# A change to a kernel

A Trainium2 kernel in Tile. Each change is traced through the code before it is run; then its result is given, and at the end why.

## The inputs

From the reference program:

~~~python
kernel_name = 'mk_conv_seq_d4_conv_nhwc64_106bd7'
~~~

The reference program's inputs, by name, type and shape:

~~~text
x: float32 [4, 64, 64, 64]
L0_conv_Wq: float32 [64, 64]
L0_conv_bq: float32 [64]
L0_conv_Wk: float32 [64, 64]
L0_conv_bk: float32 [64]
L0_conv_Wv: float32 [64, 64]
L0_conv_bv: float32 [64]
L0_conv_gamma: float32 [1]
L1_conv_ln1_g: float32 [64]
L1_conv_ln1_b: float32 [64]
L1_conv_pw1_w: float32 [64, 256]
L1_conv_pw1_b: float32 [256]
L1_conv_dw_w: float32 [3, 3, 1, 256]
L1_conv_dw_b: float32 [256]
L1_conv_sca_w: float32 [128, 128]
L1_conv_sca_b: float32 [128]
L1_conv_pw2_w: float32 [128, 64]
L1_conv_pw2_b: float32 [64]
L1_conv_beta: float32 [1, 1, 1, 64]
L1_conv_ln2_g: float32 [64]
L1_conv_ln2_b: float32 [64]
L1_conv_pw3_w: float32 [64, 256]
L1_conv_pw3_b: float32 [256]
L1_conv_pw4_w: float32 [128, 64]
L1_conv_pw4_b: float32 [64]
L1_conv_gamma: float32 [1, 1, 1, 64]
L3_conv_g_W: float32 [64, 32]
L3_conv_g_b: float32 [32]
L3_conv_phi_W: float32 [64, 32]
L3_conv_phi_b: float32 [32]
L3_conv_theta_W: float32 [64, 32]
L3_conv_theta_b: float32 [32]
L3_conv_w_W: float32 [32, 64]
L3_conv_w_b: float32 [64]
L3_conv_gamma: float32 [64]
L3_conv_beta: float32 [64]
~~~

## The kernel

This version passes the check below. Parts that the changes do not touch are left out, as marked.

~~~python
from contextlib import ExitStack
import concourse.bass as bass
import concourse.tile as tile
from concourse import mybir
from concourse.masks import make_identity
from concourse._compat import with_exitstack
F32 = mybir.dt.float32
AF = mybir.ActivationFunctionType
ALU = mybir.AluOpType
AX = mybir.AxisListType
PSUM = bass.MemoryType.PSUM
@with_exitstack
def general_path(ctx: ExitStack, tc: tile.TileContext, a: dict, out: bass.AP):
    nc = tc.nc
    B, H, W, C = a["x"].shape
    N = H * W
    assert (B, H, W, C) == (4, 64, 64, 64)
    EPS1, EPS3 = 1e-6, 1e-3
    const = ctx.enter_context(tc.tile_pool(name="const", bufs=1))
    keep = ctx.enter_context(tc.tile_pool(name="keep", bufs=1))
    big = ctx.enter_context(tc.tile_pool(name="big", bufs=3))
    xp = ctx.enter_context(tc.tile_pool(name="xp", bufs=3))
    wk = ctx.enter_context(tc.tile_pool(name="wk", bufs=8))
    vp = ctx.enter_context(tc.tile_pool(name="vp", bufs=1))
    sm = ctx.enter_context(tc.tile_pool(name="sm", bufs=3))
    pp = ctx.enter_context(tc.tile_pool(name="pp", bufs=2, space=PSUM))
    pa = ctx.enter_context(tc.tile_pool(name="pa", bufs=2, space=PSUM))
    def new_ps():
        return pp.tile([128, 1024], F32, tag="ps", name="ps")
    def new_acc():
        return pa.tile([128, 1024], F32, tag="acc", name="acc")
    def new_wk():
        return wk.tile([128, 1024], F32, tag="wk", name="wk")
    def new_big():
        return big.tile([128, 66 * 66], F32, tag="big", name="big")
    def new_x():
        return xp.tile([128, 32 * 65], F32, tag="x", name="x")[:, 0:2048]
    def new_xp():
        t = xp.tile([128, 32 * 65], F32, tag="x", name="x")
        return t.rearrange("p (w h) -> p w h", h=65)
    mm = nc.tensor.matmul
    act = nc.scalar.activation
    stt = nc.vector.scalar_tensor_tensor
    xr = keep.tile([128, 2, N], F32, name="xr")
    wy = keep.tile([128, 2, W, C], F32, name="wy")
# ... lines 46 to 50 left out
    ident = const.tile([128, 128], F32, name="ident")
    make_identity(nc, ident)
    jmat = const.tile([128, 128], F32, name="jmat")
# ... lines 54 to 56 left out
    cmat = const.tile([128, 128], F32, name="cmat")
    nc.vector.tensor_sub(cmat, ident, jmat)
    bnmat = const.tile([128, 128], F32, name="bnmat")
    nc.gpsimd.memset(bnmat, 1.0 / (B * N))
    ones = const.tile([128, 64], F32, name="ones")
    nc.gpsimd.memset(ones, 1.0)
    eps1 = const.tile([128, 1], F32, name="eps1")
    nc.gpsimd.memset(eps1, EPS1)
    eps3 = const.tile([128, 1], F32, name="eps3")
# ... lines 66 to 72 left out
    col, n_rows = {}, 0
    flat = {}
    for nm in names64 + names32 + names128:
# ... lines 76 to 81 left out
        col[nm] = n_rows
        n_rows += v.shape[0] // 128 if nm in names128 else 1
    rows = const.tile([n_rows, 128], F32, name="rows")
    nc.gpsimd.memset(rows, 0.0)
    for nm in names128:
# ... lines 87 to 90 left out
    for nm in names64 + names32:
# ... lines 92 to 97 left out
    vec = const.tile([128, n_rows], F32, name="vec")
    ps = new_ps()
# ... lines 100 to 104 left out
    def V(nm, i=0, lo=0, hi=128):
        k = col[nm] + i
        return vec[lo:hi, k : k + 1]
    gam0 = const.tile([128, 1], F32, name="gam0")
# ... lines 109 to 111 left out
    def bcast_rows(nm):
        n = a[nm].shape[0]
        t = const.tile([128, n], F32, name="bc_" + nm)
        nc.gpsimd.dma_start(
            out=t, in_=a[nm].rearrange("(o n) -> o n", o=1).to_broadcast([128, n])
        )
        return t
    bv = bcast_rows("L0_conv_bv")
# ... lines 120 to 123 left out
    def load2(nm):
        n = a[nm].shape[1]
        t = const.tile([128, n], F32, name="w_" + nm)
        for d in range(2):
            nc.gpsimd.dma_start(out=t[64 * d : 64 * d + 64, :], in_=a[nm])
        return t
    wv = load2("L0_conv_Wv")
    pw1 = load2("L1_conv_pw1_w")
    pw3 = load2("L1_conv_pw3_w")
    gw = load2("L3_conv_g_W")
    def doubled(nm):
        n = a[nm].shape[1]
        t = const.tile([128, 2, 64], F32, name="d_" + nm)
        if n < 64:
            nc.gpsimd.memset(t, 0.0)
        for d in range(2):
            for e in range(2):
                nc.gpsimd.dma_start(out=t[64 * d : 64 * d + 64, e, 0:n], in_=a[nm])
        return t.rearrange("p e n -> p (e n)")
    wq = doubled("L0_conv_Wq")
# ... lines 144 to 146 left out
    sca = const.tile([128, 128], F32, name="sca")
    nc.gpsimd.dma_start(out=sca, in_=a["L1_conv_sca_w"])
    pw2 = const.tile([128, C], F32, name="pw2")
    nc.gpsimd.dma_start(out=pw2, in_=a["L1_conv_pw2_w"])
    pw4 = const.tile([128, C], F32, name="pw4")
    nc.gpsimd.dma_start(out=pw4, in_=a["L1_conv_pw4_w"])
    www = const.tile([128, 65], F32, name="www")
# ... lines 154 to 157 left out
    diag = const.tile([128, 9, 128], F32, name="diag")
    for k in range(9):
        nc.vector.tensor_scalar_mul(diag[:, k, :], ident, V("L1_conv_dw_w", 2 * k))
    pwb = const.tile([128, 2, 2], F32, name="pwb")
    for i, (w_, sh, bi) in enumerate(
        ((pw1, "L1_conv_ln1_b", "L1_conv_pw1_b"), (pw3, "L1_conv_ln2_b", "L1_conv_pw3_b"))
    ):
        ps = new_ps()
# ... lines 166 to 168 left out
    resb = const.tile([128, 2], F32, name="resb")
    nc.vector.tensor_mul(resb[:, 0:1], V("L1_conv_pw2_b"), V("L1_conv_beta"))
    nc.vector.tensor_mul(resb[:, 1:2], V("L1_conv_pw4_b"), V("L1_conv_gamma"))
    def load_x(bp):
        xs = [new_x(), new_x()]
        for g in range(4):
            ps = new_ps()
            for i in range(8):
                nc.tensor.transpose(
                    ps[:, bass.ts(i, 128)], xr[:, bp, bass.ts(8 * g + i, 128)], ident
                )
            v = ps.rearrange("p (i b h) -> p i b h", i=8, b=2)
            for i, copy in enumerate((nc.vector.tensor_copy, nc.scalar.copy)):
                dst = xs[i][:, bass.ts(g, 512)].rearrange("p (i h) -> p i h", h=H)
                copy(dst, v[:, :, i, :])
        return xs
    def tok(x, s, j):
        if len(x.shape) == 3:
            return x[64 * s : 64 * s + 64, bass.ts(j, 8), 0:64]
        return x[64 * s : 64 * s + 64, bass.ts(j, 512)]
    def layer0(x):
# ... lines 190 to 196 left out
                nc.vector.tensor_scalar_add(q[:, cols], ps[:, 0:512], V("L0_conv_bq"))
                act(k[:, cols], ps[:, 512:1024], AF.Identity, bias=V("L0_conv_bk"))
        v = vp.tile([128, 32, C], F32, tag="v", name="v")
# ... lines 200 to 215 left out
        before = None
        for t in range(33):
            now = None
            if t < 32:
                e = [new_wk() for _ in range(4)]
                nmx = sm.tile([128, 4], F32, tag="nmx", name="nmx")
                sums = sm.tile([128, 4], F32, tag="sums", name="sums")
                vq = sm.tile([128, 4, C], F32, tag="vq", name="vq")
# ... lines 224 to 248 left out
            if now:
                nm = sm.tile([128, 1], F32, tag="nm", name="nm")
                nc.vector.tensor_reduce(nm, nmx, AX.X, ALU.min)
                wr = sm.tile([128, 4], F32, tag="wr", name="wr")
                act(wr, nmx, AF.Exp, bias=nm, scale=-1.0)
                tot = sm.tile([128, 1], F32, tag="tot", name="tot")
                prod = sm.tile([128, 4], F32, tag="prod", name="prod")
                stt(prod, sums, 1.0, wr, ALU.mult, ALU.mult, accum_out=tot)
                rec = sm.tile([128, 1], F32, tag="rec", name="rec")
# ... lines 258 to 288 left out
    def layer1(x):
# ... lines 290 to 316 left out
        ysum = sm.tile([128, 4], F32, tag="ysum", name="ysum")
# ... lines 318 to 347 left out
        ytot = sm.tile([128, 1], F32, tag="ytot", name="ytot")
        nc.vector.tensor_reduce(ytot, ysum, AX.X, ALU.add)
        ps = new_ps()
        mm(ps[:, 0:1], sca, ytot, start=True, stop=True)
        ch = sm.tile([128, 1], F32, tag="ch", name="ch")
        nc.vector.tensor_scalar(ch, ps[:, 0:1], 1.0 / N, V("L1_conv_sca_b"), ALU.mult, ALU.add)
        pw2s = sm.tile([128, C], F32, tag="pw2s", name="pw2s")
# ... lines 355 to 397 left out
    def neg_max(nmr, lhs, rhs, chunks):
        mx = sm.tile([128, 8, 4], F32, tag="mx", name="mx")
# ... lines 400 to 405 left out
        nm = sm.tile([128, 8], F32, tag="nm8", name="nm8")
        nc.vector.tensor_reduce(nm, mx, AX.X, ALU.max, negate=True)
        ps = new_ps()
        nc.tensor.transpose(ps[0:8, 0:128], nm, ident)
        nc.vector.tensor_copy(nmr, ps[0:8, 0:128])
    def layer2(x, b):
# ... lines 412 to 421 left out
        def maxima(ib):
            nmr = sm.tile([8, 128], F32, tag="nmr", name="nmr")
            neg_max(
                nmr,
                lambda r, ic: ko[0:64, bass.ts(ic, 128)],
                lambda r, jc: ko[0:64, bass.ts(jc, 512)],
                range(8 * ib, 8 * ib + 8),
            )
            nc.sync.dma_start(
                out=qm[64:65, bass.ts(ib, 1024)].rearrange("o (t n) -> o t n", t=8), in_=nmr
            )
# ... lines 433 to 480 left out
    def layer3(b):
# ... lines 482 to 502 left out
        gx = vp.tile([128, 32, 33], F32, tag="gx", name="gx")
# ... lines 504 to 519 left out
        def maxima(nb):
            nmr = sm.tile([8, 128], F32, tag="nmr", name="nmr")
# ... lines 522 to 534 left out
        for nb in range(4):
# ... lines 536 to 570 left out
            for r in range(2):
# ... lines 572 to 576 left out
                rec = sm.tile([128, 8], F32, tag="rec8", name="rec8")[p0 : p0 + 64, :]
# ... lines 578 to 584 left out
    xs = None
# ... lines 586 to 592 left out
    def channel_mean(src):
        ps = new_ps()
        for bp in range(2):
            part = sm.tile([128, C], F32, tag="part", name="part")
            nc.vector.tensor_reduce(part, src(bp).rearrange("p w c -> p c w"), AX.X, ALU.add)
            mm(ps[:, 0:C], bnmat, part, start=bp == 0, stop=bp == 1)
        return ps[:, 0:C]
    mean = const.tile([128, C], F32, name="mean")
    nc.vector.tensor_copy(mean, channel_mean(lambda bp: wy[:, bp]))
    def squares(bp):
        nc.vector.tensor_sub(wy[:, bp], wy[:, bp], mean.unsqueeze(1).to_broadcast([128, W, C]))
        t = new_big()[:, 0:N].rearrange("p (w c) -> p w c", c=C)
        act(t, wy[:, bp], AF.Square)
        return t
    scale = const.tile([128, C], F32, name="scale")
    act(scale, channel_mean(squares), AF.Sqrt, bias=eps3)
# ... lines 609 to 621 left out
LO, HI = 1e-26, 1e26
@with_exitstack
def fast_path(ctx: ExitStack, tc: tile.TileContext, a: dict, out: bass.AP, bad):
    nc = tc.nc
    B, H, W, C = a["x"].shape
    N = H * W
    assert (B, H, W, C) == (4, 64, 64, 64)
    EPS1, EPS3 = 1e-6, 1e-3
    const = ctx.enter_context(tc.tile_pool(name="const", bufs=1))
    keep = ctx.enter_context(tc.tile_pool(name="keep", bufs=1))
    big = ctx.enter_context(tc.tile_pool(name="big", bufs=5))
    ep = ctx.enter_context(tc.tile_pool(name="ep", bufs=6))
    tp = ctx.enter_context(tc.tile_pool(name="tp", bufs=2))
    xn = ctx.enter_context(tc.tile_pool(name="xn", bufs=1))
    sm = ctx.enter_context(tc.tile_pool(name="sm", bufs=2))
    pp = ctx.enter_context(tc.tile_pool(name="pp", bufs=3, space=PSUM))
    pa = ctx.enter_context(tc.tile_pool(name="pa", bufs=2, space=PSUM))
    PW = 65
    def new_ps(name="ps"):
        return pp.tile([128, 1024], F32, tag="ps", name=name)
    def new_acc(name="acc"):
        return pa.tile([128, 512], F32, tag="acc", name=name)
    def new_e(name="e"):
        return ep.tile([128, 2048], F32, tag="e", name=name)
    def new_t(name="t"):
        return tp.tile([128, 1024], F32, tag="t", name=name)
    def new_big(name):
        return big.tile([128, 4096], F32, tag="big", name=name)
    def new_pad(name="pad"):
        return big.tile([128, 66 * PW + 2], F32, tag="pad", name=name, bufs=1)
    mm = nc.tensor.matmul
    act = nc.scalar.activation
    stt = nc.vector.scalar_tensor_tensor
    X = keep.tile([128, B, 2048], F32, name="X")
    by_rows = "h (q p w) c -> p h q (w c)"
    rows_x = []
    for b in range(B):
        if b % 2 == 0:
            both = new_big("xr")
        t = both[:, bass.ts(b % 2, 2048)].rearrange("p (q n) -> p q n", n=128)
        src = a["x"][b].rearrange(by_rows, p=2, w=2)
        for g in range(2):
            for p in range(2):
                nc.sync.dma_start(
# ... lines 666 to 668 left out
    ident = const.tile([128, 128], F32, name="ident")
    make_identity(nc, ident)
    cmat = const.tile([128, 128], F32, name="cmat")
    nc.gpsimd.memset(cmat, 0.0)
    sel = new_t("sel")[:, 0:128]
    nc.gpsimd.memset(sel, 0.0)
    for s in range(2):
        nc.gpsimd.memset(cmat[64 * s : 64 * s + 64, 64 * s : 64 * s + 64], -1.0 / C)
        nc.gpsimd.memset(sel[64 * s : 64 * s + 64, s:128:32], 1.0)
    nc.vector.tensor_add(cmat, cmat, ident)
    jsel = const.tile([128, 32], F32, name="jsel")
    nc.vector.tensor_scalar_mul(jsel, sel[:, 0:32], 1.0 / C)
    bsel = const.tile([128, 128], F32, name="bsel")
    ps = new_ps()
    nc.tensor.transpose(ps[:, 0:128], sel, ident)
    nc.vector.tensor_copy(bsel, ps[:, 0:128])
    eps1 = const.tile([128, 1], F32, name="eps1")
    nc.gpsimd.memset(eps1, EPS1)
    eps3 = const.tile([128, 1], F32, name="eps3")
    nc.gpsimd.memset(eps3, EPS3)
    ones = const.tile([128, 64], F32, name="ones")
    nc.gpsimd.memset(ones, 1.0)
    def blocks(nm, weight, n_out, places, width):
        t = const.tile([128, width], F32, name=nm)
        nc.gpsimd.memset(t, 0.0)
        for s, o in places:
            nc.gpsimd.dma_start(out=t[64 * s : 64 * s + 64, o : o + n_out], in_=a[weight])
        return t
    wq = blocks("wq", "L0_conv_Wq", 64, [(s, 64 * e) for s in range(2) for e in range(2)], 128)
    wk = blocks("wk", "L0_conv_Wk", 64, [(0, 0), (1, 64)], 128)
    wv = blocks("wv", "L0_conv_Wv", 64, [(0, 0), (1, 64)], 128)
    names64 = [
        "L0_conv_bq", "L0_conv_bk", "L1_conv_ln1_g", "L1_conv_ln1_b", "L1_conv_pw2_b", "L1_conv_beta",
        "L1_conv_ln2_g", "L1_conv_ln2_b", "L1_conv_pw4_b", "L1_conv_gamma",
        "L3_conv_w_b", "L3_conv_gamma", "L3_conv_beta",
    ]
    names32 = ["L3_conv_theta_b", "L3_conv_phi_b"]
    names128 = ["L1_conv_pw1_b", "L1_conv_dw_b", "L1_conv_pw3_b", "L1_conv_sca_b", "L1_conv_dw_w"]
    col, n_rows = {}, 0
    flat = {}
    for nm in names64 + names32 + names128:
        v = a[nm]
        if len(v.shape) == 4:
            v = v.rearrange("x y z c -> (x y z c)")
        flat[nm] = v
        col[nm] = n_rows
        n_rows += v.shape[0] // 128 if nm in names128 else 1
    rows = new_t("rows")[0:n_rows, 0:128]
    for nm in names128:
        r = flat[nm].shape[0] // 128
        nc.scalar.dma_start(
            out=rows[col[nm] : col[nm] + r, :], in_=flat[nm].rearrange("(r c) -> r c", r=r)
        )
    for nm in names64 + names32:
        n = flat[nm].shape[0]
        nc.scalar.dma_start(
            out=rows[col[nm] : col[nm] + 1, :].rearrange("o (d n) -> o d n", n=n),
            in_=flat[nm].rearrange("(r d n) -> r d n", r=1, d=1).to_broadcast([1, 128 // n, n]),
        )
    vec = const.tile([128, n_rows], F32, name="vec")
    ps = new_ps()
    nc.tensor.transpose(ps[:, :n_rows], rows, ident[:n_rows, :n_rows])
    nc.vector.tensor_copy(vec, ps[:, :n_rows])
    def V(nm, i=0, lo=0, hi=128):
        k = col[nm] + i
        return vec[lo:hi, k : k + 1]
    gam0 = const.tile([128, 1], F32, name="gam0")
    nc.scalar.dma_start(
        out=gam0, in_=a["L0_conv_gamma"].rearrange("(o n) -> o n", o=1).to_broadcast([128, 1])
    )
    def bcast_rows(nm):
        n = a[nm].shape[0]
        t = const.tile([128, n], F32, name="bc_" + nm)
        nc.gpsimd.dma_start(
            out=t, in_=a[nm].rearrange("(o n) -> o n", o=1).to_broadcast([128, n])
        )
        return t
    bv = bcast_rows("L0_conv_bv")
    gb = bcast_rows("L3_conv_g_b")
    pw1 = blocks("pw1", "L1_conv_pw1_w", 256, [(0, 0), (1, 0)], 256)
    sca = const.tile([128, 128], F32, name="sca")
    nc.gpsimd.dma_start(out=sca, in_=a["L1_conv_sca_w"])
    pw2 = const.tile([128, C], F32, name="pw2")
    nc.gpsimd.dma_start(out=pw2, in_=a["L1_conv_pw2_w"])
    pw3 = blocks("pw3", "L1_conv_pw3_w", 256, [(0, 0), (1, 0)], 256)
    pw4 = const.tile([128, C], F32, name="pw4")
    nc.gpsimd.dma_start(out=pw4, in_=a["L1_conv_pw4_w"])
    thw = [
        blocks(f"thw{jj}", "L3_conv_theta_W", 32, [(s, 64 * s + 32 * jj) for s in range(2)], 128)
        for jj in range(2)
    ]
    phw = blocks("phw", "L3_conv_phi_W", 32, [(s, 32 * k) for s in range(2) for k in range(4)], 128)
    gw = blocks("gw", "L3_conv_g_W", 32, [(0, 0), (1, 32)], 64)
    wo = []
    for jj in range(2):
        t = const.tile([128, 128], F32, name=f"wo{jj}")
# ... lines 765 to 769 left out
    pwb = const.tile([128, 2, 2], F32, name="pwb")
    for i, (w_, sh, bi) in enumerate(
        ((pw1, "L1_conv_ln1_b", "L1_conv_pw1_b"), (pw3, "L1_conv_ln2_b", "L1_conv_pw3_b"))
    ):
        ps = new_ps()
        for r in range(2):
            mm(ps[:, r : r + 1], w_[0:64, bass.ts(r, 128)], V(sh, 0, 0, 64), start=True, stop=True)
        nc.vector.tensor_add(pwb[:, i, :], ps[:, 0:2], vec[:, col[bi] : col[bi] + 2])
    resb = const.tile([128, 2], F32, name="resb")
    nc.vector.tensor_mul(resb[:, 0:1], V("L1_conv_pw2_b"), V("L1_conv_beta"))
    nc.vector.tensor_mul(resb[:, 1:2], V("L1_conv_pw4_b"), V("L1_conv_gamma"))
    sums0 = const.tile([128, B, 32], F32, name="sums0")
    sums2 = const.tile([128, B, 32], F32, name="sums2")
    ext3 = const.tile([128, B, 2, 2], F32, name="ext3")
    bst = const.tile([128, B, 2, 2, 6], F32, name="bst")
    def load_x(b):
        for g in range(2):
            ps = new_ps()
            for i in range(8):
                nc.tensor.transpose(ps[:, bass.ts(i, 128)], rows_x[b][:, 8 * g + i, :], ident)
            (nc.vector.tensor_copy if g else nc.scalar.copy)(X[:, b, bass.ts(g, 1024)], ps)
            yield 3.0
    def tok(x, s, j):
        return x[64 * s : 64 * s + 64, bass.ts(j, 512)]
    items, due = [], {}
    def at(i, fn):
        due.setdefault(i, []).append(fn)
    class Lane:
        def __init__(self):
            self.now, self.next, self.gens = 0.0, 0.0, []
        def add(self, *gens):
            if not self.gens:
                self.next = self.now
            self.gens += gens
        def step(self):
            try:
                self.next = max(self.next, self.now - 8.0) + next(self.gens[0])
            except StopIteration:
                self.gens.pop(0)
        def tick(self, us):
            self.now += us
            while self.gens and self.next <= self.now:
                self.step()
        def drain(self):
            while self.gens:
                self.step()
    conv, misc = Lane(), Lane()
    class Image:
        pass
    im = [Image() for _ in range(B)]
    def project0(b):
        x, m = X[:, b], im[b]
        m.q, kv = new_big("q"), new_big("kv")
        m.k = kv[:, 0:2048]
        m.v = kv[:, 2048:4096].rearrange("p (t c) -> p t c", c=C)
        for j in range(4):
            ps = new_ps()
            for s in range(2):
                mm(
                    ps[:, bass.ts(s, 512)], wq[64 * s : 64 * s + 64, :], tok(x, s, j),
                    start=True, stop=True,
                )
            nc.vector.tensor_scalar_add(
                m.q[:, 0:N].rearrange("p (s n) -> p s n", s=2)[:, :, bass.ts(j, 512)],
                ps.rearrange("p (s n) -> p s n", s=2),
                V("L0_conv_bq"),
            )
            yield 3.0
        for j in range(2):
            ps = new_ps()
            for i in range(2):
                mm(ps[:, bass.ts(i, 512)], wk, x[:, bass.ts(2 * j + i, 512)], start=True, stop=True)
            act(m.k[:, bass.ts(j, 1024)], ps, AF.Identity, bias=V("L0_conv_bk"))
            yield 3.0
        for j in range(2):
            ps = new_ps()
            for i in range(8):
                mm(ps[:, bass.ts(i, 128)], x[:, bass.ts(8 * j + i, 128)], wv, start=True, stop=True)
            for s in range(2):
                nc.vector.tensor_add(
                    m.v[:, 16 * s + 8 * j : 16 * s + 8 * j + 8, :],
                    ps.rearrange("p (t s c) -> p t s c", s=2, c=C)[:, :, s, :],
                    bv.unsqueeze(1).to_broadcast([128, 8, C]),
                )
            yield 3.0
    def layer0(b):
        x, m, first = X[:, b], im[b], len(items)
        tiles = {}
        def scores(t):
            es = [new_e() for _ in range(2)]
            zs = sm.tile([128, 4], F32, tag="zs", name="zs", bufs=4)
            vq = sm.tile([128, C], F32, tag="vq", name="vq", bufs=4)
            for g in range(4):
                ps = new_ps()
                for r in range(2):
                    rows_ = slice(64 * r, 64 * r + 64)
                    mm(
                        ps[:, bass.ts(r, 512)], m.q[rows_, bass.ts(t, 128)],
                        m.k[rows_, bass.ts(g, 512)], start=True, stop=True,
                    )
                act(
                    es[g // 2][:, bass.ts(g % 2, 1024)], ps, AF.Exp, bias=SHIFT0,
                    accum_out=zs[:, g : g + 1],
                )
            tiles[t] = es, vq, zs
        def scale(t):
            es, vq, zs = tiles[t]
            tot = sums0[:, b, t : t + 1]
            nc.vector.tensor_reduce(tot, zs, AX.X, ALU.add)
            rec = sm.tile([128, 1], F32, tag="rec", name="rec")
            nc.vector.reciprocal(rec, tot)
            nc.vector.tensor_scalar_mul(vq, m.v[:, t, :], rec)
        def products(p, half):
            accs = [new_acc() for _ in range(2)]
            for t in (2 * p, 2 * p + 1):
                es, vq, _ = tiles[t]
                for g in range(2):
                    for r in range(2):
                        mm(
                            accs[g][64 * r : 64 * r + 64, :], vq,
                            es[half][:, 1024 * g + 512 * r : 1024 * g + 512 * r + 512],
                            start=t == 2 * p, stop=t == 2 * p + 1,
                        )
            for g in range(2):
                xs = x[:, bass.ts(2 * half + g, 512)]
                stt(xs, accs[g], gam0, xs, ALU.mult, ALU.add)
        for t in range(32):
            items.append((lambda t=t: scores(t), 3.6))
        for p in range(16):
            for half in range(2):
                at(first + 2 * p + 2 + half, lambda p=p, half=half: products(p, half))
        for t in range(32):
            at(first + t, lambda t=t: scale(t))
    def norm(x, g, y):
        var = None
        for jp in range(2):
            ps = new_ps()
            for i in range(2):
                mm(ps[:, bass.ts(i, 512)], cmat, x[:, bass.ts(2 * jp + i, 512)], start=True, stop=True)
            t = new_t()
            act(t, ps, AF.Square)
            nc.vector.tensor_copy(y[:, bass.ts(jp, 1024)], ps)
            yield 7.0
            if var is None:
                var = new_ps("var")
            for i in range(2):
                p = 32 * (2 * jp + i)
                mm(var[p : p + 32, 0:512], jsel, t[:, bass.ts(i, 512)], start=True, stop=True)
        t = new_t()
        act(t[:, 0:512], var[:, 0:512], AF.Sqrt, bias=eps1)
        nc.vector.reciprocal(t[:, 512:1024], t[:, 0:512])
        yield 10.0
# ... lines 922 to 932 left out
    def layer1(b):
        x = X[:, b]
        y = xn.tile([128, 2048], F32, tag="xn", name="xn")
        yield from norm(x, V("L1_conv_ln1_g"), y)
        yg = new_big("yg")[:, 0:N].rearrange("p (w h) -> p w h", h=H)
        ysum = sm.tile([128, 4], F32, tag="ysum", name="ysum")
# ... lines 939 to 976 left out
        ytot = sm.tile([128, 1], F32, tag="ytot", name="ytot")
        nc.vector.tensor_reduce(ytot, ysum, AX.X, ALU.add)
        yield 3.5
        ps = new_ps()
        mm(ps[:, 0:1], sca, ytot, start=True, stop=True)
        ch = sm.tile([128, 1], F32, tag="ch", name="ch")
        nc.vector.tensor_scalar(ch, ps[:, 0:1], 1.0 / N, V("L1_conv_sca_b"), ALU.mult, ALU.add)
        pw2s = sm.tile([128, C], F32, tag="pw2s", name="pw2s")
# ... lines 985 to 999 left out
        z = xn.tile([128, 2048], F32, tag="xn", name="xn")
# ... lines 1001 to 1021 left out
    def features2(b):
        x = X[:, b]
        im[b].ko = ko = new_big("ko")
        kv = ko[:, 0:N].rearrange("p (a e n) -> p a e n", e=2, n=128)
        for g in range(2):
            ps = new_ps()
            for i in range(8):
                nc.tensor.transpose(ps[:, bass.ts(i, 128)], x[:, bass.ts(8 * g + i, 128)], ident)
            for e in range(2):
                src = ps[64 * e : 64 * e + 64, :].rearrange("p (a n) -> p a n", n=128)
                for d, copy in enumerate((nc.vector.tensor_copy, nc.scalar.copy)):
                    copy(kv[64 * d : 64 * d + 64, bass.ts(g, 8), e, :], src)
            yield 7.0
    def layer2(b):
        x, m, first = X[:, b], im[b], len(items)
        xw = x.rearrange("p (w h) -> p w h", h=H)
        m.ph = None
        m.zs = sm.tile([128, 32, 4], F32, tag="zs2", name="zs2")
        es, acc = {}, {}
        quads = ((0, 0), (1, 0), (0, 1), (1, 1))
        def scores(n):
            ib = n // 8
            for jb in range(4 * (n % 8), 4 * (n % 8) + 4):
                ps = new_ps()
                for r, c in quads:
                    rows_ = slice(64 * r, 64 * r + 64)
                    mm(
                        ps[64 * c : 64 * c + 64, bass.ts(r, 512)],
                        m.ko[rows_, 128 * jb + 64 * c : 128 * jb + 64 * c + 64],
                        m.ko[rows_, bass.ts(2 * ib + r, 512)], start=True, stop=True,
                    )
                if jb % 2 == 0:
                    e = new_e()
                es[n, jb] = e[:, bass.ts(jb % 2, 1024)]
                act(es[n, jb], ps, AF.Exp, bias=SHIFT2, accum_out=m.zs[:, jb, ib : ib + 1])
# ... lines 1057 to 1072 left out
        def turn(ib):
            ps = new_ps()
            for i in range(4):
                nc.tensor.transpose(
                    ps[:, bass.ts(i, 128)], m.ph[:, 2048 + 128 * i : 2176 + 128 * i], ident
                )
            nc.vector.tensor_copy(
                m.ph[:, bass.ts(ib, 512)].rearrange("p (r q h) -> p q r h", r=2, q=4),
                ps[:, 0:512].rearrange("p (q r h) -> p q r h", q=4, r=2),
            )
# ... lines 1083 to 1087 left out
    def close2(b):
        x, m = X[:, b], im[b]
        nc.vector.tensor_reduce(sums2[:, b, :], m.zs, AX.X, ALU.add)
        rz = sm.tile([128, 32], F32, tag="rz2", name="rz2")
        nc.vector.reciprocal(rz, sums2[:, b, :])
        for i in range(4):
            d = m.ph[:, bass.ts(i, 512)].rearrange("p (w h) -> p w h", h=H)
            nc.vector.tensor_mul(d, d, rz[:, bass.ts(i, 8)].unsqueeze(2).to_broadcast([128, 8, H]))
            xs = x[:, bass.ts(i, 512)]
            nc.vector.tensor_add(xs, xs, m.ph[:, bass.ts(i, 512)])
            yield 2.0
    wys = {}
    def open3(b):
        x, m = X[:, b], im[b]
        m.tg = new_big("tg")
        m.th = m.tg[:, 0:1024]
        m.gx = m.tg[:, 1024:2048].rearrange("p (t d) -> p t d", d=32)
        ps = new_ps()
        for nb in range(2):
            for jj in range(2):
                mm(
                    ps[:, bass.ts(nb, 512)], thw[jj], x[:, bass.ts(2 * nb + jj, 512)],
                    start=jj == 0, stop=jj == 1,
                )
        nc.vector.tensor_scalar_add(m.th, ps, V("L3_conv_theta_b"))
        yield 3.5
        for j in range(4):
            ps = new_ps()
            for s in range(2):
                mm(
                    ps[:, bass.ts(s, 512)], phw[64 * s : 64 * s + 64, :], tok(x, s, j),
                    start=True, stop=True,
                )
            nc.vector.tensor_scalar_add(
                m.ph[:, 0:N].rearrange("p (s n) -> p s n", s=2)[:, :, bass.ts(j, 512)],
                ps.rearrange("p (s n) -> p s n", s=2), V("L3_conv_phi_b"),
            )
            yield 3.5
        ps = new_ps()
        for t in range(16):
            mm(ps[:, bass.ts(t, 64)], x[:, bass.ts(t, 128)], gw, start=True, stop=True)
        for s in range(2):
            nc.vector.tensor_add(
                m.gx[:, bass.ts(s, 16), :],
                ps.rearrange("p (t s d) -> p t s d", s=2, d=32)[:, :, s, :],
                gb.unsqueeze(1).to_broadcast([128, 16, 32]),
            )
        yield 3.5
    def layer3(b):
        m, first = im[b], len(items)
        es, st = {}, {}
        def scores(n):
            nb, mc = n // 32, n % 32
            e = es[n] = new_e()
            tiles = [new_ps(), new_ps()]
            for k in range(4):
                rows_ = slice(32 * k, 32 * k + 32)
                mm(
                    tiles[k // 2][:, bass.ts(k % 2, 512)], m.ph[rows_, bass.ts(mc, 128)],
                    m.th[rows_, bass.ts(nb, 512)], start=True, stop=True,
                )
            for kp in range(2):
                act(e[:, bass.ts(kp, 1024)], tiles[kp], AF.Exp)
# ... lines 1151 to 1175 left out
        def totals():
            z, yz = st["z"], st["yz"]
            for k in range(4):
                mm(
                    z[32 * k : 32 * k + 32, :], ones[:, 0:32], m.tg[:, 2048 + 512 * k : 2560 + 512 * k],
                    start=False, stop=True,
                )
            nc.scalar.copy(yz[:, 512:1024], z)
            nc.vector.reciprocal(yz[:, 512:1024], yz[:, 512:1024])
            nc.vector.tensor_mul(yz[:, 0:512], yz[:, 0:512], yz[:, 512:1024])
        def close(nb):
# ... lines 1187 to 1194 left out
            wy = wys[b][:, bass.ts(nb, 1024)]
            act(wy, ps, AF.Identity, bias=V("L3_conv_w_b"))
            for i in range(2):
                nc.vector.bn_stats(bst[:, b, nb, i, :], wy[:, bass.ts(i, 512)])
            for i, op in enumerate((ALU.max, ALU.min)):
                nc.vector.tensor_reduce(ext3[:, b, nb, i : i + 1], yz[:, 512:1024], AX.X, op)
        for n in range(64):
            items.append((lambda n=n: scores(n), 1.0))
            at(first + n + 2, lambda n=n: products(n))
            if n % 32 == 31:
                at(first + n + (2 if n == 63 and b < 2 else 4), totals)
                at(first + n + 8, lambda n=n: close(n // 32))
    conv_from, misc_from, misc_to = {}, {}, {}
    for b in range(B):
        if b:
            misc_to[len(items)] = True
        layer0(b)
        if b + 1 < B:
            gens = [load_x(i) for i in range(1, B)] if b == 0 else []
            misc_from[32 * b + 2 if b == 0 else 32 * b + 16] = gens + [project0(b + 1)]
        conv_from[32 * b + 34] = layer1(b)
    misc_from[112] = [features2(0)]
    for b in range(B):
        misc_to[len(items)] = True
        f = len(items)
        layer2(b)
        more = [features2(b + 1)] if b + 1 < B else []
        if b == 0:
            misc_from[f + 16] = more
        else:
            misc_from[f + 3] = [close2(b - 1), open3(b - 1)]
            misc_from[f + 22] = more
            misc_to[len(items)] = True
            layer3(b - 1)
    f = len(items)
    misc_from[f - 56] = [close2(B - 1), open3(B - 1)]
    misc_to[f] = True
    layer3(B - 1)
    for gen in (load_x(0), project0(0)):
        for _ in gen:
            pass
    def run():
        for i in range(max(max(due) + 1, len(items))):
            if i in misc_to:
                misc.drain()
            if i in misc_from:
                misc.add(*misc_from[i])
            if i in conv_from:
                conv.add(conv_from[i])
            us = 1.0
            if i < len(items):
                fn, us = items[i]
                fn()
            for lane in (conv, misc):
                lane.tick(us)
            for fn in due.get(i, []):
                fn()
            for lane in (conv, misc):
                lane.tick(us)
    with tc.manual_schedule(engines={mybir.EngineType.PE, mybir.EngineType.Activation, mybir.EngineType.DVE}):
        run()
    half = new_t("half")[:, 0:128]
    for i in range(2):
        nc.vector.tensor_scalar_mul(half[:, 64 * i : 64 * i + 64], ident[:, 0:64], 0.5)
    for i in range(2):
        cols = slice(64 * i, 64 * i + 64)
        stt(half[:, cols], ident[:, 64:128], 0.5, half[:, cols], ALU.mult, ALU.add)
    mv = sm.tile([128, 2], F32, tag="mv", name="mv")
    nc.vector.bn_aggr(mv, bst.rearrange("p b n i s -> p (b n i s)"))
    ps = new_ps()
    mm(ps[:, 0:1], half, mv[:, 0:1], start=True, stop=True)
    mean = sm.tile([128, 1], F32, tag="mean", name="mean")
    nc.vector.tensor_copy(mean, ps[:, 0:1])
    dm = sm.tile([128, 1], F32, tag="dm", name="dm")
# ... lines 1269 to 1272 left out
    scale = sm.tile([128, 1], F32, tag="scale", name="scale")
# ... lines 1274 to 1276 left out
    shift = sm.tile([128, 1], F32, tag="shift", name="shift")
# ... lines 1278 to 1305 left out
    good = sm.tile([128, 3], F32, tag="good", name="good")
# ... lines 1307 to 1313 left out
    ps = new_ps()
    mm(ps[0:1, 0:3], ones[:, 0:1], good, start=True, stop=True)
    cnt = sm.tile([1, 1], F32, tag="cnt", name="cnt")
# ... lines 1317 to 1319 left out
def conv_seq_kernel(ctx: ExitStack, tc: tile.TileContext, a: dict, out: bass.AP):
    nc = tc.nc
    flag = ctx.enter_context(tc.tile_pool(name="flag", bufs=1))
    bad = flag.tile([1, 1], mybir.dt.int32, name="bad")
    fast_path(tc, a, out, bad)
    n_bad = nc.values_load(bad[0:1, 0:1], min_val=0, max_val=1 << 20)
    with tc.If(n_bad > 0):
        general_path(tc, a, out)
_INS = [
# ... lines 1329 to 1335 left out
_OUTS = [((4, 64, 64, 64), "float32")]
def kernel(**inputs):
# ... lines 1338 to 1344 left out
    for name in _INS:
        v = _np.ascontiguousarray(inputs[name])
        arrays[f"in_{name}_dram"] = v
        args[name] = nc.dram_tensor(
            f"in_{name}_dram", v.shape, _mybir.dt.from_np(v.dtype), kind="ExternalInput"
        ).ap()
    outs = [
        nc.dram_tensor(f"out_{i}_dram", shape, _mybir.dt.from_np(_np.dtype(dtype)), kind="ExternalOutput").ap()
        for i, (shape, dtype) in enumerate(_OUTS)
# ... lines 1354 to 1359 left out
~~~

## The check

Each version is built for the chip and then run in the instruction-level simulator with its race detector on. The run must end, and the outputs must be finite and agree with the reference within bounds. A version can fail by a data race, a semaphore race, a deadlock, NaN or inf, wrong values, a read of memory that it has not written, or a refusal by the build. The simulator fills memory that was never written with NaN and refuses most reads of bytes that still belong to an earlier tile. Tile gives a tile its slot at its first write; tiles of one tag take their slots in the order in which the code first writes them, while other ready work may be reordered; a deadlock over slots is found when the kernel is built.

## Change 1, to the kernel above

~~~diff
--- before.py
+++ after.py
@@ -655,50 +655,46 @@
     X = keep.tile([128, B, 2048], F32, name="X")
     by_rows = "h (q p w) c -> p h q (w c)"
     rows_x = []
-    for b in range(B):
+    def fetch_x(b, queues):
         if b % 2 == 0:
-            both = new_big("xr")
-        t = both[:, bass.ts(b % 2, 2048)].rearrange("p (q n) -> p q n", n=128)
+            fetch_x.both = new_big("xr")
+        t = fetch_x.both[:, bass.ts(b % 2, 2048)].rearrange("p (q n) -> p q n", n=128)
         src = a["x"][b].rearrange(by_rows, p=2, w=2)
         for g in range(2):
             for p in range(2):
-                nc.sync.dma_start(
+                queues[g].dma_start(
                     out=t[64 * p : 64 * p + 64, bass.ts(g, 8)], in_=src[p, :, bass.ts(g, 8)]
                 )
         rows_x.append(t)
+    qk = const.tile([64, 128], F32, name="qk")
+    nc.scalar.dma_start(out=qk[:, 0:64], in_=a["L0_conv_Wq"])
+    nc.scalar.dma_start(out=qk[:, 64:128], in_=a["L0_conv_Wk"])
+    bq = const.tile([64, 1], F32, name="bq")
+    nc.scalar.dma_start(out=bq, in_=a["L0_conv_bq"].rearrange("(n o) -> n o", o=1))
+    fetch_x(0, (nc.sync, nc.scalar))
+    gam0 = const.tile([128, 1], F32, name="gam0")
+    nc.sync.dma_start(
+        out=gam0, in_=a["L0_conv_gamma"].rearrange("(o n) -> o n", o=1).to_broadcast([128, 1])
+    )
     ident = const.tile([128, 128], F32, name="ident")
     make_identity(nc, ident)
-    cmat = const.tile([128, 128], F32, name="cmat")
-    nc.gpsimd.memset(cmat, 0.0)
-    sel = new_t("sel")[:, 0:128]
-    nc.gpsimd.memset(sel, 0.0)
-    for s in range(2):
-        nc.gpsimd.memset(cmat[64 * s : 64 * s + 64, 64 * s : 64 * s + 64], -1.0 / C)
-        nc.gpsimd.memset(sel[64 * s : 64 * s + 64, s:128:32], 1.0)
-    nc.vector.tensor_add(cmat, cmat, ident)
-    jsel = const.tile([128, 32], F32, name="jsel")
-    nc.vector.tensor_scalar_mul(jsel, sel[:, 0:32], 1.0 / C)
-    bsel = const.tile([128, 128], F32, name="bsel")
-    ps = new_ps()
-    nc.tensor.transpose(ps[:, 0:128], sel, ident)
-    nc.vector.tensor_copy(bsel, ps[:, 0:128])
-    eps1 = const.tile([128, 1], F32, name="eps1")
-    nc.gpsimd.memset(eps1, EPS1)
-    eps3 = const.tile([128, 1], F32, name="eps3")
-    nc.gpsimd.memset(eps3, EPS3)
-    ones = const.tile([128, 64], F32, name="ones")
-    nc.gpsimd.memset(ones, 1.0)
     def blocks(nm, weight, n_out, places, width):
         t = const.tile([128, width], F32, name=nm)
         nc.gpsimd.memset(t, 0.0)
         for s, o in places:
             nc.gpsimd.dma_start(out=t[64 * s : 64 * s + 64, o : o + n_out], in_=a[weight])
         return t
-    wq = blocks("wq", "L0_conv_Wq", 64, [(s, 64 * e) for s in range(2) for e in range(2)], 128)
-    wk = blocks("wk", "L0_conv_Wk", 64, [(0, 0), (1, 64)], 128)
     wv = blocks("wv", "L0_conv_Wv", 64, [(0, 0), (1, 64)], 128)
+    def bcast_rows(nm):
+        n = a[nm].shape[0]
+        t = const.tile([128, n], F32, name="bc_" + nm)
+        nc.gpsimd.dma_start(
+            out=t, in_=a[nm].rearrange("(o n) -> o n", o=1).to_broadcast([128, n])
+        )
+        return t
+    bv = bcast_rows("L0_conv_bv")
     names64 = [
-        "L0_conv_bq", "L0_conv_bk", "L1_conv_ln1_g", "L1_conv_ln1_b", "L1_conv_pw2_b", "L1_conv_beta",
+        "L1_conv_ln1_g", "L1_conv_ln1_b", "L1_conv_pw2_b", "L1_conv_beta",
         "L1_conv_ln2_g", "L1_conv_ln2_b", "L1_conv_pw4_b", "L1_conv_gamma",
         "L3_conv_w_b", "L3_conv_gamma", "L3_conv_beta",
     ]
@@ -716,34 +712,21 @@
     rows = new_t("rows")[0:n_rows, 0:128]
     for nm in names128:
         r = flat[nm].shape[0] // 128
-        nc.scalar.dma_start(
+        nc.sync.dma_start(
             out=rows[col[nm] : col[nm] + r, :], in_=flat[nm].rearrange("(r c) -> r c", r=r)
         )
     for nm in names64 + names32:
         n = flat[nm].shape[0]
-        nc.scalar.dma_start(
+        nc.sync.dma_start(
             out=rows[col[nm] : col[nm] + 1, :].rearrange("o (d n) -> o d n", n=n),
             in_=flat[nm].rearrange("(r d n) -> r d n", r=1, d=1).to_broadcast([1, 128 // n, n]),
         )
     vec = const.tile([128, n_rows], F32, name="vec")
-    ps = new_ps()
-    nc.tensor.transpose(ps[:, :n_rows], rows, ident[:n_rows, :n_rows])
-    nc.vector.tensor_copy(vec, ps[:, :n_rows])
+    for b in range(1, B):
+        fetch_x(b, (nc.sync, nc.sync))
     def V(nm, i=0, lo=0, hi=128):
         k = col[nm] + i
         return vec[lo:hi, k : k + 1]
-    gam0 = const.tile([128, 1], F32, name="gam0")
-    nc.scalar.dma_start(
-        out=gam0, in_=a["L0_conv_gamma"].rearrange("(o n) -> o n", o=1).to_broadcast([128, 1])
-    )
-    def bcast_rows(nm):
-        n = a[nm].shape[0]
-        t = const.tile([128, n], F32, name="bc_" + nm)
-        nc.gpsimd.dma_start(
-            out=t, in_=a[nm].rearrange("(o n) -> o n", o=1).to_broadcast([128, n])
-        )
-        return t
-    bv = bcast_rows("L0_conv_bv")
     gb = bcast_rows("L3_conv_g_b")
     pw1 = blocks("pw1", "L1_conv_pw1_w", 256, [(0, 0), (1, 0)], 256)
     sca = const.tile([128, 128], F32, name="sca")
@@ -767,17 +750,63 @@
             p = 64 * s + 32 * jj
             nc.gpsimd.dma_start(out=t[p : p + 32, 64 * s : 64 * s + 64], in_=a["L3_conv_w_W"])
         wo.append(t)
+    wq = const.tile([128, 128], F32, name="wq")
+    bqk = const.tile([128, 1], F32, name="bqk")
+    cmat = const.tile([128, 128], F32, name="cmat")
+    nc.gpsimd.memset(cmat, 0.0)
+    sel = new_t("sel")[:, 0:128]
+    nc.gpsimd.memset(sel, 0.0)
+    for s in range(2):
+        nc.gpsimd.memset(cmat[64 * s : 64 * s + 64, 64 * s : 64 * s + 64], -1.0 / C)
+        nc.gpsimd.memset(sel[64 * s : 64 * s + 64, s:128:32], 1.0)
+    jsel = const.tile([128, 32], F32, name="jsel")
+    bsel = const.tile([128, 128], F32, name="bsel")
+    eps1 = const.tile([128, 1], F32, name="eps1")
+    nc.gpsimd.memset(eps1, EPS1)
+    eps3 = const.tile([128, 1], F32, name="eps3")
+    nc.gpsimd.memset(eps3, EPS3)
+    ones = const.tile([128, 64], F32, name="ones")
+    nc.gpsimd.memset(ones, 1.0)
     pwb = const.tile([128, 2, 2], F32, name="pwb")
-    for i, (w_, sh, bi) in enumerate(
-        ((pw1, "L1_conv_ln1_b", "L1_conv_pw1_b"), (pw3, "L1_conv_ln2_b", "L1_conv_pw3_b"))
-    ):
+    resb = const.tile([128, 2], F32, name="resb")
+    def fold_qk():
         ps = new_ps()
-        for r in range(2):
-            mm(ps[:, r : r + 1], w_[0:64, bass.ts(r, 128)], V(sh, 0, 0, 64), start=True, stop=True)
-        nc.vector.tensor_add(pwb[:, i, :], ps[:, 0:2], vec[:, col[bi] : col[bi] + 2])
-    resb = const.tile([128, 2], F32, name="resb")
-    nc.vector.tensor_mul(resb[:, 0:1], V("L1_conv_pw2_b"), V("L1_conv_beta"))
-    nc.vector.tensor_mul(resb[:, 1:2], V("L1_conv_pw4_b"), V("L1_conv_gamma"))
+        for i in range(2):
+            nc.tensor.transpose(ps[0:64, bass.ts(i, 64)], qk[:, bass.ts(i, 64)], ident[0:64, 0:64])
+        t = new_t("qkt")[0:64, 0:256]
+        nc.vector.tensor_copy(
+            t.rearrange("p (i d n) -> p i d n", i=2, d=2),
+            ps[0:64, 0:128].rearrange("p (i n) -> p i n", i=2).unsqueeze(2).to_broadcast([64, 2, 2, 64]),
+        )
+        ps = new_ps()
+        mm(ps[:, 0:128], t[:, 0:128], t[:, 128:256], start=True, stop=True)
+        mm(ps[:, 512:513], t[:, 128:256], bq, start=True, stop=True)
+        nc.vector.tensor_copy(wq, ps[:, 0:128])
+        nc.vector.tensor_copy(bqk, ps[:, 512:513])
+    def setup():
+        nc.vector.tensor_add(cmat, cmat, ident)
+        nc.vector.tensor_scalar_mul(jsel, sel[:, 0:32], 1.0 / C)
+        ps = new_ps()
+        nc.tensor.transpose(ps[:, 0:128], sel, ident)
+        nc.tensor.transpose(ps[:, 512 : 512 + n_rows], rows, ident[:n_rows, :n_rows])
+        nc.vector.tensor_copy(bsel, ps[:, 0:128])
+        nc.vector.tensor_copy(vec, ps[:, 512 : 512 + n_rows])
+        yield 5.0
+        ps = new_ps()
+        for i, (w_, sh, bi) in enumerate(
+            ((pw1, "L1_conv_ln1_b", "L1_conv_pw1_b"), (pw3, "L1_conv_ln2_b", "L1_conv_pw3_b"))
+        ):
+            for r in range(2):
+                mm(
+                    ps[:, 2 * i + r : 2 * i + r + 1], w_[0:64, bass.ts(r, 128)], V(sh, 0, 0, 64),
+                    start=True, stop=True,
+                )
+            nc.vector.tensor_add(
+                pwb[:, i, :], ps[:, 2 * i : 2 * i + 2], vec[:, col[bi] : col[bi] + 2]
+            )
+        nc.vector.tensor_mul(resb[:, 0:1], V("L1_conv_pw2_b"), V("L1_conv_beta"))
+        nc.vector.tensor_mul(resb[:, 1:2], V("L1_conv_pw4_b"), V("L1_conv_gamma"))
+        yield 3.0
     sums0 = const.tile([128, B, 32], F32, name="sums0")
     sums2 = const.tile([128, B, 32], F32, name="sums2")
     ext3 = const.tile([128, B, 2, 2], F32, name="ext3")
@@ -819,39 +848,31 @@
     im = [Image() for _ in range(B)]
     def project0(b):
         x, m = X[:, b], im[b]
-        m.q, kv = new_big("q"), new_big("kv")
-        m.k = kv[:, 0:2048]
-        m.v = kv[:, 2048:4096].rearrange("p (t c) -> p t c", c=C)
-        for j in range(4):
-            ps = new_ps()
-            for s in range(2):
-                mm(
-                    ps[:, bass.ts(s, 512)], wq[64 * s : 64 * s + 64, :], tok(x, s, j),
-                    start=True, stop=True,
-                )
-            nc.vector.tensor_scalar_add(
-                m.q[:, 0:N].rearrange("p (s n) -> p s n", s=2)[:, :, bass.ts(j, 512)],
-                ps.rearrange("p (s n) -> p s n", s=2),
-                V("L0_conv_bq"),
-            )
-            yield 3.0
-        for j in range(2):
-            ps = new_ps()
-            for i in range(2):
-                mm(ps[:, bass.ts(i, 512)], wk, x[:, bass.ts(2 * j + i, 512)], start=True, stop=True)
-            act(m.k[:, bass.ts(j, 1024)], ps, AF.Identity, bias=V("L0_conv_bk"))
-            yield 3.0
-        for j in range(2):
-            ps = new_ps()
-            for i in range(8):
-                mm(ps[:, bass.ts(i, 128)], x[:, bass.ts(8 * j + i, 128)], wv, start=True, stop=True)
-            for s in range(2):
-                nc.vector.tensor_add(
-                    m.v[:, 16 * s + 8 * j : 16 * s + 8 * j + 8, :],
-                    ps.rearrange("p (t s c) -> p t s c", s=2, c=C)[:, :, s, :],
-                    bv.unsqueeze(1).to_broadcast([128, 8, C]),
-                )
-            yield 3.0
+        m.q, yv = new_big("q"), new_big("yv")
+        m.y = yv[:, 0:2048]
+        m.v = yv[:, 2048:4096].rearrange("p (t c) -> p t c", c=C)
+        for j, w in ((0, "q"), (0, "v"), (1, "q"), (2, "q"), (1, "v"), (3, "q")):
+            ps = new_ps()
+            if w == "q":
+                for s in range(2):
+                    mm(
+                        ps[:, bass.ts(s, 512)], wq[64 * s : 64 * s + 64, :], tok(x, s, j),
+                        start=True, stop=True,
+                    )
+                nc.vector.tensor_scalar_add(
+                    m.q[:, 0:N].rearrange("p (s n) -> p s n", s=2)[:, :, bass.ts(j, 512)],
+                    ps.rearrange("p (s n) -> p s n", s=2), bqk,
+                )
+            else:
+                for i in range(8):
+                    mm(ps[:, bass.ts(i, 128)], x[:, bass.ts(8 * j + i, 128)], wv, start=True, stop=True)
+                for s in range(2):
+                    nc.vector.tensor_add(
+                        m.v[:, 16 * s + 8 * j : 16 * s + 8 * j + 8, :],
+                        ps.rearrange("p (t s c) -> p t s c", s=2, c=C)[:, :, s, :],
+                        bv.unsqueeze(1).to_broadcast([128, 8, C]),
+                    )
+            yield 3.4
     def layer0(b):
         x, m, first = X[:, b], im[b], len(items)
         tiles = {}
@@ -865,7 +886,7 @@
                     rows_ = slice(64 * r, 64 * r + 64)
                     mm(
                         ps[:, bass.ts(r, 512)], m.q[rows_, bass.ts(t, 128)],
-                        m.k[rows_, bass.ts(g, 512)], start=True, stop=True,
+                        x[rows_, bass.ts(g, 512)], start=True, stop=True,
                     )
                 act(
                     es[g // 2][:, bass.ts(g % 2, 1024)], ps, AF.Exp, bias=SHIFT0,
@@ -891,8 +912,11 @@
                             start=t == 2 * p, stop=t == 2 * p + 1,
                         )
             for g in range(2):
-                xs = x[:, bass.ts(2 * half + g, 512)]
-                stt(xs, accs[g], gam0, xs, ALU.mult, ALU.add)
+                cols = bass.ts(2 * half + g, 512)
+                stt(
+                    (x if p == 15 else m.y)[:, cols], accs[g], gam0,
+                    (m.y if p else x)[:, cols], ALU.mult, ALU.add,
+                )
         for t in range(32):
             items.append((lambda t=t: scores(t), 3.6))
         for p in range(16):
@@ -1211,7 +1235,7 @@
         layer0(b)
         if b + 1 < B:
             gens = [load_x(i) for i in range(1, B)] if b == 0 else []
-            misc_from[32 * b + 2 if b == 0 else 32 * b + 16] = gens + [project0(b + 1)]
+            misc_from[32 * b + 16] = gens + [project0(b + 1)]
         conv_from[32 * b + 34] = layer1(b)
     misc_from[112] = [features2(0)]
     for b in range(B):
@@ -1230,10 +1254,14 @@
     misc_from[f - 56] = [close2(B - 1), open3(B - 1)]
     misc_to[f] = True
     layer3(B - 1)
-    for gen in (load_x(0), project0(0)):
-        for _ in gen:
+    def run():
+        fold_qk()
+        for _ in load_x(0):
             pass
-    def run():
+        first = project0(0)
+        next(first)
+        misc.add(first)
+        conv_from[3] = setup()
         for i in range(max(max(due) + 1, len(items))):
             if i in misc_to:
                 misc.drain()
~~~

### Trace

1. The diff, hunk by hunk.
- Loads: the loop becomes `fetch_x(b, queues)`, tag "big". New `qk` [64,128] and `bq` [64,1] on the scalar queue. `gam0` moves to sync, image 0 is fetched early and images 1 to 3 after `vec`. The early `cmat`, `sel`, `bsel`, eps and `ones` block and the old `wq`/`wk` go.
- Names: `L0_conv_bq` and `L0_conv_bk` leave `names64`. `rows = new_t("rows")` (tag "t") is now filled by sync DMAs, and its transpose goes.
- After `wo`: `wq`, `bqk`, `cmat`, `sel = new_t("sel")` (tag "t"), memsets and `pwb`/`resb` tiles. New `fold_qk()` uses `new_t("qkt")` (tag "t") and two "ps" tiles. New generator `setup()` holds the removed PE and DVE work.
- `project0`: no k, `m.y` in its place, `bqk` as bias, new order.
- `layer0`: keys are `x`. `products` accumulates into `m.y` and writes `x` at p = 15.
- Schedule: `misc_from[32 * b + 16]` for every b. `run()` starts with `fold_qk()`, `load_x(0)`, one step of `project0(0)`, then `conv_from[3] = setup()`.

2. `fetch_x`. b = 0 sets `fetch_x.both`, b = 1 uses its upper half, b = 2 takes a new tile, b = 3 its upper half. Two "big" tiles are used, as before. The attribute exists before b = 1 reads it. HWDGE DMAs from SP and ACT into disjoint halves need no mutual order. Closed.

3. Does folding the weights preserve the scores? `t[:, 0:128]` is Wq transposed, twice side by side, and `t[:, 128:256]` is Wk transposed, likewise. The product is out[m,n] = sum over d of Wq[m,d]·Wk[n,d] on 128 by 128. With `wq[64s:64s+64]` as stationary, q'[n] = sum over m of M[m,n]·x[m], and its dot product with the raw key column gives the bilinear term. `bqk` = Wk·bq supplies the query bias term. The key bias adds a value that depends only on the query, which the division by `tot` cancels. Values are sound in exact arithmetic. Both matmul operands are SBUF at partition 0, and outputs at columns 0 and 512 of a [128,1024] fp32 tile lie in separate banks. Legal.

4. `products` and `x`. Is `x` overwritten while scores still read it? For b = 0, p = 0 reads `x` and writes `m.y`; p = 7 reads and writes `m.y`; p = 15 reads `m.y` and writes `x`. The p = 15 calls are due at first + 32 and first + 33, while scores(31) is issued at first + 31. Tile tracks the write after the read. Closed.

5. "big" slots, five. xr(0,1), xr(2,3), q0 and yv0 take four. q1 takes the fifth, and yv1 needs the first xr, whose last readers are in `load_x(1)`, earlier in the same lane. Closed.

6. First reads of `vec`, `bsel`, `jsel`. `setup()` is added at i = 3, and layer1(0) joins the same conv lane at i = 34, behind it. `project0` now uses `bqk`, written by `fold_qk`. The names removed from `names64` have no printed fast-path reader through `V` left. Closed on the printed lines; `layer1` and `norm` are partly left out.

7. Tag "t". The pool is `tp = ctx.enter_context(tc.tile_pool(name="tp", bufs=2))`, and `new_t` gives no other `bufs`, so there are two slots. First writes in code order are:
- `rows`, by sync DMAs: slot 0.
- `sel`, by `nc.gpsimd.memset(sel, 0.0)`: slot 1.
- `qkt`, by `nc.vector.tensor_copy(t.rearrange(...), ...)` in `fold_qk`: needs a slot that `rows` or `sel` has released.

When is either released? The readers of `rows` are now only `nc.tensor.transpose(ps[:, 512 : 512 + n_rows], rows, ...)` in `setup()`. The readers of `sel` are `tensor_scalar_mul(jsel, sel[:, 0:32], ...)` and `nc.tensor.transpose(ps[:, 0:128], sel, ident)`, also in `setup()`.

8. Could those readers run ahead of `qkt`'s write? `run()` is called inside `tc.manual_schedule(engines={PE, Activation, DVE})`, which puts those three engines' instructions in the order the code issues them. In that order `fold_qk()` comes first, then `load_x(0)`, the first step of `project0(0)`, items 0 to 3, and only then, at i = 3, the first step of `setup()`.

On DVE, the `qkt` copy stands ahead of the `jsel` multiply. On PE, `mm(ps[:, 0:128], t[:, 0:128], t[:, 128:256], ...)` stands ahead of both transposes and needs the copy's data.

9. The cycle by hand. The DVE copy waits for slot 0 or 1. Slot 0 needs the PE transpose of `rows`. That transpose is behind the fold matmul on PE, and the fold matmul needs the DVE copy. Slot 1 needs the DVE `jsel` multiply, which is behind the copy itself, and the PE transpose of `sel`, behind the same matmul.

Neither slot can come free first. Does the earlier version escape this? There `sel` and `rows` were both read, by their transposes and the `jsel` multiply, outside `run()` and before any third "t" tile, so both slots were free when `norm` asked. The move of the readers into `setup()` together with the new third tile closes the loop.

10. Might `qkt` take a slot before `sel`, since the gpsimd memset can drift? Tiles of one tag are first written in code order, and `sel` is coded ahead of `qkt`, so no. `qkt` is a full tile of [128,1024] with the same tag, whatever its slice [0:64, 0:256], so it cannot share either slot.

11. Remaining places. "ps" has three slots; `fold_qk` uses two in turn, and `setup` evacuates its tiles with DVE copies or adds. `const` loses `wk`, 512 bytes, and gains `qk`, 512 bytes, plus two 4-byte columns before padding, so growth is small.

12. Weighing: folding, the `m.y` ping and the lane order hold. The tag "t" wait is certain on every schedule, since both holders are released only by instructions ordered after the one that waits. A deadlock over slots is found while the kernel is built, before any simulated access. The forecast is a deadlock at the `qkt` copy in `fold_qk`.

Verdict before the run: it deadlocks (chance of passing: 3 in 100).

### Result

The version deadlocked.

~~~text
DeadlockException: Deadlock detected!
Tile qkt_222 (needed by I-223, InstTensorCopy from kernel.py::777) is waiting for a slot of tag 't' of pool 'tp' (bufs=2); all of that tag's slots are held by rows_110, sel_193.
Tile pad_2277 (needed by I-2278, InstMemset from kernel.py::965) is waiting for a slot of tag 'pad' (without tag= or offset=, a tile's tag is its name) of pool 'big' (bufs=1); all of that tag's slots are held by pad_1800.
If the tiles on a line above must be live at the same time, raise bufs= for their tag or give some of them another tag.
  line 1383, in kernel: with _tile.TileContext(nc) as tc:
~~~

## Trying a fix

Steps 7 to 9 found this fault: `qkt_222` waits at I-223 for tag `t` of `tp` (bufs=2), held by `rows_110` and `sel_193`. The `pad_2277` line is likely the stalled queues' consequence. `qkt` needs a free slot; tag `e` is unused until `scores(0)`, so borrowing there costs no space.

~~~diff
--- before.py
+++ after.py
@@ -774,5 +774,5 @@
         for i in range(2):
             nc.tensor.transpose(ps[0:64, bass.ts(i, 64)], qk[:, bass.ts(i, 64)], ident[0:64, 0:64])
-        t = new_t("qkt")[0:64, 0:256]
+        t = new_e("qkt")[0:64, 0:256]
         nc.vector.tensor_copy(
             t.rearrange("p (i d n) -> p i d n", i=2, d=2),
~~~

`qkt` becomes the first of six `e` tiles and is last read by the two fold matmuls, ahead of every `scores` on PE, so its slot is free again before `scores(2)` needs a sixth. `rows` and `sel` keep both `t` slots until `setup()`, which precedes `norm` in the lane. No pool grows by this. The `pad` line and left-out lines are the remaining risk: a second fault could show there. Chance of passing: 88 in 100.

The patched version passed the check.

The run confirms that taking `qkt` from tag `e` removes the wait, and that the `pad` line did not return, as the try's "likely" supposed; the patched version was not run on a chip. The patch cures the fault for the check. It adds no tile to tag `t` and keeps every part of the change, giving up only one early use of an `e` slot. No other printed place needs mending.

## Why change 1 failed

A tile that asks for a slot of a full tag waits until the last use of one of the tiles that hold it is done. If every holder has a use that stands, on an engine kept in order, behind the waiting instruction or behind one that needs its result, no slot can come free. The rule comes from the message together with the issue order under `tc.manual_schedule`. Before the change, the reads of `sel` and `rows` stood ahead of `run()`, and no third tile of the tag came before them.

On a chip. The build stops while the instructions are being ordered, so no program exists and nothing reaches a chip.

The trace in hindsight. Steps 7 to 9 decided it, and the run of the patched version bears them out.

Step 5 is true as far as it goes, but it leaves out image 0's `yg` from `new_big("yg")`, which also draws on tag "big". `project0(1)` is added at i = 16 behind three `load_x` generators of two 3.0 yields each. Each item ticks the lane twice by 3.6, so the lane reaches `project0(1)` near i = 18, and q1 and yv1 come ahead of `yg`, whose `layer1(0)` is added at i = 34. `yg` can then take the slot of xr(2,3), whose last readers are in `load_x(3)`.

To carry over. When setup work moves into a generator that runs later inside a manually ordered region, list for each pool tag which tiles it leaves unread, and check that, once the slots are all held, no new tile of that tag is first written by an instruction that those reads stand behind, directly or through an instruction that needs its result.
